# A change to a kernel

A Trainium2 kernel in Tile. Each change is traced through the code before it is run; then its result is given, and at the end why.

## The inputs

From the reference program:

~~~python
kernel_name = 'mk_recurrent_d2_jaxref_r8_9585d6'
~~~

The reference program's inputs, by name, type and shape:

~~~text
L0_attn_x: float32 [4, 512, 128]
L0_attn_Wq: float32 [128, 1024]
L0_attn_Wk: float32 [128, 1024]
L0_attn_Wv: float32 [128, 1024]
L0_attn_Wo: float32 [1024, 128]
L0_attn_betas: float32 [1, 16, 1, 64]
L0_attn_memory0: float32 [1, 16, 64, 64]
L0_attn_z0: float32 [1, 16, 1, 64]
L0_ffn_Wr: float32 [128, 8]
L0_ffn_Wg: float32 [8, 128, 64]
L0_ffn_Wu: float32 [8, 128, 64]
L0_ffn_Wd: float32 [8, 64, 128]
L0_ffn_Sg: float32 [128, 128]
L0_ffn_Su: float32 [128, 128]
L0_ffn_Sd: float32 [128, 128]
L0_ffn_expert_bias: float32 [8]
L1_attn_Wq: float32 [128, 128]
L1_attn_bq: float32 [128]
L1_attn_Wk: float32 [128, 128]
L1_attn_bk: float32 [128]
L1_attn_Wv: float32 [128, 128]
L1_attn_bv: float32 [128]
L1_attn_Wo: float32 [128, 128]
L1_attn_bo: float32 [128]
L1_attn_phase_modulators: float32 [16, 16]
L1_attn_interference_weights: float32 [16]
L1_ffn_wg1: float32 [128, 32]
L1_ffn_bg1: float32 [32]
L1_ffn_wg2: float32 [32, 8]
L1_ffn_w_in: float32 [8, 128, 256]
L1_ffn_w_out: float32 [8, 256, 128]
~~~

## The kernel

This version passes the check below. Parts that the changes do not touch are left out, as marked.

~~~python
import math
from contextlib import ExitStack
import numpy as np
import concourse.bass as bass
import concourse.tile as tile
from concourse import bass_isa, mybir
from concourse.masks import make_identity
from concourse._compat import with_exitstack
F32 = mybir.dt.float32
I32 = mybir.dt.int32
BF16 = mybir.dt.bfloat16
U32 = mybir.dt.uint32
AF = mybir.ActivationFunctionType
ALU = mybir.AluOpType
AX = mybir.AxisListType
PSUM = bass.MemoryType.PSUM
P = 128
B, S, D = 4, 512, 128
NT = 16
EPS = 1e-5
H0, DK, LSEG = 16, 64, 64
NEG = -1e30
SUM_MIN, SUM_MAX = 1e-25, 1e30
CUT = 600.0
NE, F0 = 8, 64
HF, G1 = 256, 32
H1, D1, WL = 16, 8, 16
WC = 8
KERR = 2.7e-18 * 1000000.0
SCALE1 = 1.0 / math.sqrt(D1)
COS_IS_ONE = 2.0**-13
A = 0.325
LIMIT = 0.65
NF = 3
POLY = 6
STRIP = 50
ROWS1 = 65
MEET = (((0, 0), (0, 1), (1, 0), (1, 1)), ((0, 2), (2, 0), (1, 2), (2, 1)))
MAGIC = 1.5 * 2.0**23
TWO_PI = 6.283185
def channel_weights():
    s = LIMIT * np.cos((np.arange(161) + 0.5) * np.pi / 161)
    a = (1 - np.cos((np.arange(81) + 0.5) * np.pi / 81)) / 2
    parts = [np.exp(f * A * s) for f in (1, 2, 3)] + [s * s, s, np.ones_like(s)]
    c = np.linalg.lstsq(np.stack(parts, 1), np.exp(np.outer(s, a)), rcond=1e-15)[0]
    return np.polynomial.chebyshev.chebfit(2 * a - 1, c.T, POLY).T
def bc(ap, axis, n):
    shape = list(ap.shape)
    return ap.unsqueeze(axis).to_broadcast(shape[:axis] + [n] + shape[axis:])
class Kernel:
    def __init__(self, ctx, tc, ins, out):
        self.ctx, self.tc, self.nc, self.i, self.out = ctx, tc, tc.nc, ins, out
    def tiles_of(self, x, n):
        b, g, p = n // 4, (n // 2) % 2, n % 2
        return x[b].rearrange("(g q p t) d -> g p q t d", g=2, q=32, p=2, t=4)[g, p]
    def load_first(self, pool, pool_attn):
# ... lines 57 to 60 left out
        self.wr = pool.tile([P, NE], F32, name="wr")
        nc.gpsimd.dma_start(out=self.wr, in_=i["L0_ffn_Wr"])
        self.ebias = pool.tile([P, NE], F32, name="ebias")
        nc.gpsimd.dma_start(out=self.ebias, in_=i["L0_ffn_expert_bias"].partition_broadcast(P))
        self.sg = pool.tile([P, 128], F32, name="sg")
        nc.gpsimd.dma_start(out=self.sg, in_=i["L0_ffn_Sg"])
        self.su = pool.tile([P, 128], F32, name="su")
        nc.gpsimd.dma_start(out=self.su, in_=i["L0_ffn_Su"])
        self.sd = pool.tile([P, D], F32, name="sd")
        nc.gpsimd.dma_start(out=self.sd, in_=i["L0_ffn_Sd"])
        self.wg = pool.tile([P, NE, F0], F32, name="wg")
        nc.sync.dma_start(out=self.wg, in_=i["L0_ffn_Wg"].rearrange("e d f -> d e f"))
        self.wu = pool.tile([P, NE, F0], F32, name="wu")
        nc.sync.dma_start(out=self.wu, in_=i["L0_ffn_Wu"].rearrange("e d f -> d e f"))
        self.wd = pool.tile([P, NE // 2, D], F32, name="wd")
# ... lines 76 to 79 left out
        for w in ("Wq", "Wk", "Wv"):
            t = pool_attn.tile([P, H0 * DK], F32, name=f"l0{w}")
            nc.sync.dma_start(out=t, in_=i[f"L0_attn_{w}"])
            self.wqkv.append(t)
        self.wo = pool_attn.tile([P, H0, D], F32, name="l0wo")
# ... lines 85 to 89 left out
        be = i["L0_attn_betas"][0, :, 0].rearrange("(hp a p) v -> a p hp v", a=2, p=2)
        self.gate = pool_attn.tile([P, 4, 2, DK], F32, name="gate")
# ... lines 92 to 97 left out
    def load_memory(self, pool):
# ... lines 99 to 102 left out
        for k in range(3):
            t = pool.tile([P, 4, 2, 2, DK + 1], F32, name=f"mz{k}")
# ... lines 105 to 111 left out
        self.cap = pool.tile([P, 2, LSEG], F32, name="cap")
# ... lines 113 to 120 left out
    def load_memory_any(self, pool):
        nc, i = self.nc, self.i
        self.mz0 = pool.tile([P, 4, 2, DK + 1], F32, name="mz0")
# ... lines 124 to 130 left out
        self.mask = pool.tile([P, LSEG], F32, name="mask")
# ... lines 132 to 138 left out
    def load_second_any(self, pool, keep):
        nc, i = self.nc, self.i
        for w in ("q", "k"):
            t = pool.tile([P, 4, 4, 32], F32, name=f"l1w{w}")
# ... lines 143 to 146 left out
            bt = pool.tile([P, 4], F32, name=f"l1b{w}")
# ... lines 148 to 152 left out
        self.wv = pool.tile([P, D], F32, name="l1wv")
        nc.sync.dma_start(out=self.wv, in_=i["L1_attn_Wv"])
        self.bv = pool.tile([P, D], F32, name="l1bv")
        nc.gpsimd.dma_start(out=self.bv, in_=i["L1_attn_bv"].partition_broadcast(P))
        self.w1["o"] = keep.tile([P, D], F32, name="l1wo")
        nc.sync.dma_start(out=self.w1["o"], in_=i["L1_attn_Wo"])
    def load_second(self, pool):
        nc, i = self.nc, self.i
        self.w1, self.b1, self.wt, self.bt = {}, {}, {}, {}
        for w in ("q", "k", "v"):
            self.w1[w] = pool.tile([P, D], F32, name=f"l1w{w}")
            nc.sync.dma_start(out=self.w1[w], in_=i[f"L1_attn_W{w}"])
            flat = pool.tile([P, D], F32, name=f"l1b{w}f")
            nc.gpsimd.dma_start(out=flat, in_=i[f"L1_attn_b{w}"].partition_broadcast(P))
            self.wt[w] = pool.tile([P, D], F32, name=f"l1w{w}t")
            self.bt[w] = pool.tile([P, D], F32, name=f"l1b{w}t")
# ... lines 169 to 173 left out
            if w != "v":
                self.b1[w] = pool.tile([P, 1], F32, name=f"l1b{w}")
                nc.gpsimd.dma_start(out=self.b1[w], in_=i[f"L1_attn_b{w}"].unsqueeze(1))
        self.b1["o"] = pool.tile([P, D], F32, name="l1bo")
        nc.gpsimd.dma_start(out=self.b1["o"], in_=i["L1_attn_bo"].partition_broadcast(P))
        self.pm = pool.tile([P, WL, H1], F32, name="pm")
# ... lines 180 to 182 left out
        self.iw = pool.tile([P, WL], F32, name="iw")
# ... lines 184 to 186 left out
        self.pm_hw = pool.tile([P, 2], F32, name="pm_hw")
        self.iw_hw = pool.tile([P, 1], F32, name="iw_hw")
        phases = i["L1_attn_phase_modulators"].rearrange("w (q m o) -> o q w m", o=2, q=4)
        self.wo_rep = pool.tile([P, 4, D], F32, name="wo_rep")
# ... lines 191 to 202 left out
    def load_experts(self, pool):
        nc, i = self.nc, self.i
        self.wg1 = pool.tile([P, G1], F32, name="wg1")
        nc.gpsimd.dma_start(out=self.wg1, in_=i["L1_ffn_wg1"])
        self.bg1 = pool.tile([G1, 1], F32, name="bg1")
        nc.gpsimd.dma_start(out=self.bg1, in_=i["L1_ffn_bg1"].unsqueeze(1))
        self.wg2 = pool.tile([G1, NE], F32, name="wg2")
        nc.gpsimd.dma_start(out=self.wg2, in_=i["L1_ffn_wg2"])
        self.w_in = pool.tile([P, NE, HF], F32, name="w_in")
        nc.sync.dma_start(out=self.w_in, in_=i["L1_ffn_w_in"].rearrange("e d h -> d e h"))
        self.w_out = pool.tile([P, NE, 2, D], F32, name="w_out")
# ... lines 214 to 217 left out
    def layernorm(self, pool, psum, layer):
        nc = self.nc
        mv = pool.tile([P, NT, 2], F32, name=f"mv{layer}")
        for n in range(NT):
            st = pool.tile([P, 6], F32, name=f"st{layer}_{n}", tag="st", bufs=3)
            nc.vector.bn_stats(st, self.x[:, n, :])
            nc.vector.bn_aggr(mv[:, n, :], st)
        rstd = pool.tile([P, NT], F32, name=f"rstd{layer}")
        nc.scalar.activation(rstd, mv[:, :, 1], AF.Sqrt, bias=self.eps)
        nc.vector.reciprocal(rstd, rstd)
        xnT = self.top.tile([P, NT, P], F32, name=f"xnT{layer}", tag="xnT")
        for b in range(B):
            pt = psum.tile([P, 4, P], F32, name=f"lnt{layer}_{b}", tag="t", bufs=2)
            for k in range(4):
                n = b * 4 + k
                xn = pool.tile([P, D], F32, name=f"xn{layer}_{n}", tag="xn", bufs=4)
# ... lines 234 to 240 left out
    def top_two(self, pool, vals, layer):
        nc = self.nc
        top = pool.tile([P, NT, 8], F32, name=f"top{layer}")
        idx = pool.tile([P, NT, 8], U32, name=f"idx{layer}")
# ... lines 245 to 247 left out
        idf = pool.tile([P, NT, 2], F32, name=f"idf{layer}")
        nc.vector.tensor_copy(idf, idx[:, :, 0:2])
        at = []
        for k in range(2):
            m = pool.tile([P, NT, NE], F32, name=f"at{layer}_{k}")
# ... lines 253 to 257 left out
    def pin(self, ins):
        return self.tc.keep_in_program_order(ins)
    def mm1(self, *args, **kw):
        return self.pin(self.nc.tensor.matmul(*args, **kw))
    def act1(self, *args, **kw):
        return self.pin(self.nc.scalar.activation(*args, **kw))
    def vec1(self, ins):
        return self.pin(ins)
    def ffn0(self, xnT):
        nc, tc = self.nc, self.tc
        g0 = self.top.tile([P, NT, D], F32, name="g0", tag="g")
        with tc.tile_pool(name="f0", bufs=1) as pool, tc.tile_pool(
            name="f0p", bufs=1, space=PSUM
        ) as psum:
            lp = psum.tile([P, NT, NE], F32, name="lp0", tag="sh")
# ... lines 273 to 276 left out
            lg = pool.tile([P, NT, NE], F32, name="lg0")
            nc.vector.tensor_tensor(lg, lp, bc(self.ebias, 1, NT), ALU.add)
            top, at = self.top_two(pool, lg, 0)
            ex = pool.tile([P, NT], F32, name="ex")
            nc.vector.tensor_tensor(ex, top[:, :, 1], top[:, :, 0], ALU.subtract)
            nc.scalar.activation(ex, ex, AF.Exp)
            p1 = pool.tile([P, NT], F32, name="p1")
            nc.vector.tensor_scalar_add(p1, ex, 1.0)
            nc.vector.reciprocal(p1, p1)
            p2 = pool.tile([P, NT], F32, name="p2")
            nc.vector.tensor_mul(p2, ex, p1)
            rw = pool.tile([P, NT, NE], F32, name="rw")
# ... lines 289 to 291 left out
            for b in range(B):
                toks = xnT[:, b * 4 : b * 4 + 4, :]
                def glu(w_gate, w_up, name):
                    pg = psum.tile([P, 4, P], F32, name=f"pg{name}", tag="pg", bufs=2)
                    pu = psum.tile([P, 4, P], F32, name=f"pu{name}", tag="pu", bufs=2)
                    nc.tensor.matmul(pg, lhsT=w_gate, rhs=toks, start=True, stop=True)
                    nc.tensor.matmul(pu, lhsT=w_up, rhs=toks, start=True, stop=True)
                    h = pool.tile([P, 4, P], F32, name=f"h{name}", tag="h", bufs=3)
                    nc.scalar.activation(h, pg, AF.Silu)
                    nc.vector.tensor_mul(h, h, pu)
                    return h
                acc = pool.tile([P, 4, D], F32, name=f"acc0_{b}", tag="acc", bufs=2)
                h = glu(self.sg, self.su, f"s{b}")
                sh = psum.tile([P, 4, D], F32, name=f"sh{b}", tag="sh")
# ... lines 306 to 310 left out
                for j in range(NE // 2):
# ... lines 312 to 316 left out
                    for r in range(2):
                        e, half = 2 * j + r, slice(r * 64, r * 64 + 64)
                        eo = psum.tile([P, 4, D], F32, name=f"eo{b}_{e}", tag=f"eo{r}")
# ... lines 320 to 332 left out
    def attn0(self, xnT, g0):
        nc, tc = self.nc, self.tc
        halves = [slice(0, 64), slice(64, 128)]
        self.sums0 = self.late.tile([P, 2, 2, 4], F32, name="sums0")
        nc.vector.memset(self.sums0, 1.0)
        with tc.tile_pool(name="a0", bufs=2) as pool, tc.tile_pool(
            name="a0p", bufs=1, space=PSUM
        ) as psum:
            nc.scalar.activation(self.gate, self.gate, AF.Sigmoid)
            gate2 = pool.tile([P, 4, 2, DK], F32, name="gate2", bufs=1)
            nc.vector.tensor_scalar(gate2, self.gate, -1.0, 1.0, ALU.mult, ALU.add)
            vone = []
            for k in range(3):
                t = pool.tile([P, 4, 2, DK + 1], F32, name=f"vone{k}", bufs=1)
# ... lines 347 to 349 left out
            def wide(name):
                return psum.tile([P, 2, S], F32, name=name, tag="w", bufs=3)
            def narrow(name):
                return psum.tile([P, S], F32, name=name, tag="t", bufs=2)
            def project(h):
                if h >= 2 * B:
                    return []
                qkv[h] = dst = [
                    pool.tile([P, 32, 64], F32, name=f"pj{h}_{wi}", tag=f"pj{wi}")
# ... lines 359 to 377 left out
            def blocks(n, w):
                s = n % 4
                return qkv[n // 4][w][:, s * 8 : s * 8 + 8, :]
            def scores(n):
# ... lines 382 to 391 left out
                e = pool.tile([P, 2, 4, P], F32, name=f"E{n}", tag="E")
# ... lines 393 to 399 left out
            def last(n):
                return n % 8 == 7
            def elu_exp(n, w):
                t = pool.tile([P, 8, 64], F32, name=f"elu{w}{n}", tag=f"elu{w}")
                self.vec1(nc.vector.tensor_scalar_min(t, blocks(n, w), 0.0))
                self.act1(t, t, AF.Exp)
                seg[n][w] = t
            def elu(n, w):
                t = seg[n][w]
                self.vec1(nc.vector.scalar_tensor_tensor(
                    t, blocks(n, w), 0.0, t, ALU.max, ALU.add
                ))
            def key_sums(n):
                z = pool.tile([P, 8], F32, name=f"zs{n}", tag="zs")
                self.vec1(nc.vector.tensor_reduce(z, seg[n][1], AX.X, ALU.add))
                seg[n]["z"] = z
            def turn(n, src, name):
                ps = narrow(f"{name}{n}").rearrange("p (hp c) -> p hp c", hp=4)
                for hp in range(4):
                    self.pin(nc.tensor.transpose(
                        ps[:, hp], src[:, 2 * hp : 2 * hp + 2, :].rearrange("d a j -> d (a j)"),
                        self.ident,
                    ))
                return ps.rearrange("p hp (x d) -> p hp x d", x=2)
            def keys(n):
                t = pool.tile([P, 4, 2, DK], F32, name=f"sk{n}", tag="sk")
                self.act1(t, turn(n, seg[n][1], "pk"), AF.Copy)
                seg[n]["sk"] = t
            def values(n):
                t = vone[n % 3]
                self.act1(t[:, :, :, 0:DK], turn(n, blocks(n, 2), "pv"), AF.Copy)
            def heads(ps):
                return ps[:, :, 0 : 4 * (DK + 1)].rearrange("p x (y v) -> p x y v", v=DK + 1)
            def over(t):
                return t.rearrange("p (x hp) y d -> p x (hp y) d", x=2)
            def divided(ps, t, r, sums):
                self.vec1(nc.vector.reciprocal(r, sums))
                self.vec1(nc.vector.tensor_tensor(
                    over(t), heads(ps)[:, :, :, 0:DK], bc(r, 3, DK), ALU.mult
                ))
            def memory(n):
# ... lines 441 to 450 left out
                t = seg[n]["t1"] = pool.tile([P, 4, 2, DK], F32, name=f"t1{n}", tag="t1")
                r = pool.tile([P, 2, 4], F32, name=f"rm{n}", tag="rm")
# ... lines 453 to 479 left out
            def attend(n):
# ... lines 481 to 489 left out
                sums = pool.tile([P, 2, 4], F32, name=f"rd{n}", tag="rd")
# ... lines 491 to 495 left out
                t = pool.tile([P, 4, 2, DK], F32, name=f"t2{n}", tag="t2")
# ... lines 497 to 500 left out
            def attended(n):
                if n % 4 == 0:
                    attT[n // 4] = pool.tile([P, 4, 4, P], F32, name=f"attT{n}", tag="attT")
                ps = narrow(f"pa{n}").rearrange("p (hp c) -> p hp c", hp=4)
                for hp in range(4):
                    self.pin(nc.tensor.transpose(
                        ps[:, hp, :], seg[n]["att"][:, hp].rearrange("i p v -> i (p v)"),
                        self.ident,
                    ))
                self.act1(attT[n // 4][:, n % 4], ps, AF.Copy)
            def output(h):
# ... lines 512 to 520 left out
                sg = pool.tile([P, 2, D], F32, name=f"sg{h}", tag="sg")
# ... lines 522 to 569 left out
    def ffn1(self, xnT, between=()):
        nc, tc = self.nc, self.tc
        between = list(between)
        g1 = self.top.tile([P, NT, D], F32, name="g1", tag="g")
        with tc.tile_pool(name="f1", bufs=1) as pool, tc.tile_pool(
            name="f1p", bufs=1, space=PSUM
        ) as psum:
            lp = psum.tile([P, NT, NE], F32, name="lp1", tag="lp")
            for b in range(B):
                pg = psum.tile([P, 4, P], F32, name=f"pgr{b}", tag="ph", bufs=3)
# ... lines 580 to 583 left out
                gT = pool.tile([G1, 4, P], F32, name=f"gT{b}", tag="gT", bufs=2)
# ... lines 585 to 590 left out
            pb = pool.tile([P, NT, NE], F32, name="pb")
            sm = pool.tile([P, NT], F32, name="sm")
# ... lines 593 to 599 left out
            gw = pool.tile([P, NT, NE], F32, name="gw")
# ... lines 601 to 603 left out
            acc = pool.tile([P, NT, D], F32, name="acc1")
            done = None
            for b in range(B):
                toks = xnT[:, b * 4 : b * 4 + 4, :]
                for e in range(NE):
# ... lines 609 to 611 left out
                    h = pool.tile([P, 2, 4, P], F32, name=f"h1_{b}_{e}", tag="h", bufs=3)
                    for c in range(2):
                        ph = psum.tile([P, 4, P], F32, name=f"ph{b}_{e}_{c}", tag="ph", bufs=3)
# ... lines 615 to 619 left out
                    eo = psum.tile([P, 4, D], F32, name=f"eo1_{b}_{e}", tag="eo", bufs=3)
# ... lines 621 to 642 left out
    def cos_turns(self, out, turns, tmp):
        nc = self.nc
        nc.vector.tensor_scalar(tmp, turns, 0.25, MAGIC, ALU.add, ALU.add)
        nc.vector.scalar_tensor_tensor(tmp, tmp, MAGIC, turns, ALU.subtract, ALU.subtract)
        nc.scalar.activation(out, tmp, AF.Sin, bias=self.half_pi[: out.shape[0]], scale=-TWO_PI)
    def scales1(self, pool, keep):
        nc = self.nc
        nc.vector.tensor_scalar_mul(self.pm, self.pm, 1.0 / (2.0 * math.pi))
        tmp = pool.tile([P, WL, H1], F32, name="pmt")
        self.cos_turns(self.pm, self.pm, tmp)
        self.scl = keep.tile([P, H1, WL], F32, name="scl")
        nc.vector.scalar_tensor_tensor(
            self.scl.rearrange("p h w -> p w h"), self.pm, SCALE1, self.pm, ALU.mult, ALU.mult
        )
        nc.vector.tensor_scalar_mul(self.iw, self.iw, 1.0 / WL)
    def chebyshev(self, pool, a2, name):
        nc = self.nc
        rows, n = a2.shape
        t = pool.tile([rows, POLY + 1, n], F32, name=f"t{name}")
        nc.vector.memset(t[:, 0], 1.0)
        nc.vector.tensor_scalar_add(t[:, 1], a2, -1.0)
        for k in range(2, POLY + 1):
            nc.vector.scalar_tensor_tensor(
                t[:, k], t[:, 1], 2.0, t[:, k - 1], ALU.mult, ALU.mult
            )
            nc.vector.tensor_sub(t[:, k], t[:, k], t[:, k - 2])
        return t
    def mixing1(self, pool, keep):
        nc = self.nc
        w = channel_weights()
        self.to_den = keep.tile([P, 2, 4, 4, WL], F32, name="to_den")
        self.to_mix = keep.tile([P, 2, 2, 4, 32], F32, name="to_mix")
        nc.gpsimd.memset(self.to_mix, 0.0)
        self.diag = keep.tile([P, 4, 4], F32, name="diag")
        r = pool.tile([P, 1], F32, name="r")
# ... lines 678 to 682 left out
        of = {}
        for each in (32, WL, D1):
            m = pool.tile([P, 4], F32, name=f"of{each}")
            nc.gpsimd.memset(m, 1.0)
            for at in range(0, P, each * 4):
                part = m[at : at + each * 4]
                nc.gpsimd.affine_select(
                    out=part, in_=part, pattern=[[-each, 4]], compare_op=ALU.is_ge, fill=0.0,
                    base=0, channel_multiplier=1,
                )
                nc.gpsimd.affine_select(
                    out=part, in_=part, pattern=[[each, 4]], compare_op=ALU.is_ge, fill=0.0,
                    base=each - 1, channel_multiplier=-1,
                )
            of[each] = m
        self.count = keep.tile([P, 4, 4], F32, name="count")
        nc.gpsimd.memset(self.count, 0.0)
        nc.gpsimd.memset(self.count[64:65, 2], 1.0)
        nc.vector.tensor_scalar_mul(self.count[0:32, 1], of[D1][0:32], SCALE1)
        nc.vector.tensor_scalar_mul(self.count[32:64, 0], of[D1][32:64], SCALE1**2)
        for at in range(0, P, 32):
            rows = slice(at, at + 32)
            nc.vector.tensor_scalar_mul(
                self.count[rows, 3], of[D1][rows], SCALE1**2 * (1.0 if at == 96 else 2.0)
            )
        cw = pool.tile([P, 6, POLY + 1], F32, name="cw")
# ... lines 709 to 711 left out
        a2 = pool.tile([P, H1 * WL], F32, name="a2")
        nc.vector.tensor_scalar_mul(a2, self.scl.rearrange("p h w -> p (h w)"), 2.0 / SCALE1)
        t = self.chebyshev(pool, a2, "hw")
        for x in range(2):
            own = pool.tile([P, POLY + 1], F32, name=f"own{x}")
            for j in range(3):
                sel = pool.tile([P, 1], F32, name=f"sel{x}_{j}")
# ... lines 719 to 721 left out
                else:
                    nc.vector.scalar_tensor_tensor(
                        own, cw[:, 3 * x + j], sel, own, ALU.mult, ALU.add
                    )
            acc = pool.tile([P, H1 * WL], F32, name=f"acc_{x}")
            nc.vector.tensor_scalar_mul(acc, t[:, 0], own[:, 0:1])
            for k in range(1, POLY + 1):
                nc.vector.scalar_tensor_tensor(
                    acc, t[:, k], own[:, k : k + 1], acc, ALU.mult, ALU.add
                )
            nc.vector.tensor_tensor(
                self.to_den[:, x], acc.rearrange("p (q u w) -> p u q w", u=4, q=4),
                bc(bc(of[32], 1, 4), 3, WL), ALU.mult,
            )
        turns = pool.tile([P, 2], F32, name="turns")
        nc.vector.tensor_scalar_mul(turns, self.pm_hw, 1.0 / (2.0 * math.pi))
        tmp = pool.tile([P, 2], F32, name="turns_t")
        self.cos_turns(turns, turns, tmp)
        b2 = pool.tile([P, 2], F32, name="b2")
        nc.vector.scalar_tensor_tensor(b2, turns, 2.0, turns, ALU.mult, ALU.mult)
        t = self.chebyshev(pool, b2, "u")
        c = pool.tile([P, 6, 2], F32, name="c6")
        part = pool.tile([P, 6, 2], F32, name="c6p")
        for k in range(POLY + 1):
            nc.vector.tensor_tensor(
                part if k else c, bc(cw[:, :, k], 2, 2), bc(t[:, k], 1, 6), ALU.mult
            )
            if k:
                nc.vector.tensor_add(c, c, part)
        nc.vector.tensor_scalar(c, c, self.iw_hw, 1.0 / WL, ALU.mult, ALU.mult)
        for x in range(2):
            for j in range(3):
                ch = pool.tile([P, 2, 4], F32, name=f"ch{x}_{j}")
                nc.vector.tensor_tensor(
                    ch, bc(c[:, 3 * x + j], 2, 4), bc(of[WL], 1, 2), ALU.mult
                )
                nc.vector.tensor_copy(
                    self.to_mix[:, x, :, :, 9 * j : 9 * j + D1], bc(ch, 3, D1)
                )
    def begin1(self):
        nc, keep = self.nc, self.keep1
        self.bounds = keep.tile([P, 2 * B * H1 + 2], F32, name="bounds")
        self.feat = keep.tile([P, 16, ROWS1 + P], F32, name="feat")
        nc.gpsimd.memset(self.feat[:, :, ROWS1 - 1 : ROWS1], 1.0)
        self.sets1 = []
        for k in range(2):
            strip = keep.tile([P, 4, H1, STRIP], F32, name=f"strip{k}")
            nc.gpsimd.memset(strip, 0.0)
            nc.gpsimd.memset(strip[:, :, :, 26:27], 1.0)
            lin = keep.tile([P, 2, 4, 4, 32], F32, name=f"lin{k}")
            nc.gpsimd.memset(lin, 0.0)
            self.sets1.append((strip, lin))
        self.rows1 = keep.tile([P, 4, S], F32, name="rows1")
        nc.gpsimd.memset(self.rows1[64:65], 1.0)
        self.rows2 = keep.tile([P, 4, S], F32, name="rows2")
        self.now1, self.banks1, self.inv1, self.prod1 = {}, {}, {}, {}
    def prepare1(self, b, xnT):
        nc, pool, psum = self.nc, self.a1q, self.a1qp
        toks = xnT[:, b * 4 : b * 4 + 4, :]
        strip, lin = self.sets1[b % 2]
        norms = self.bounds[:, 0 : 2 * B * H1].rearrange("p (a b h) -> p a b h", a=2, b=B)
        now = self.now1[b] = {"strip": strip, "lin": lin}
        def tokens(w):
            def pe():
                ps = psum.tile([P, 4, D], F32, name=f"pt{w}{b}", tag="prep")
                for k in range(4):
                    self.mm1(
                        ps[:, k, :], lhsT=xnT[:, b * 4 + k, :], rhs=self.wt[w],
                        start=True, stop=True,
                    )
                return ps
            def rest(ps):
                if w == "v":
                    self.vec1(nc.vector.tensor_tensor(
                        strip[:, :, :, 18:26], ps.rearrange("p k (h d) -> p k h d", d=D1),
                        bc(self.bt[w].rearrange("p (h d) -> p h d", d=D1), 1, 4), ALU.add,
                    ))
                    return
                t = pool.tile([P, 4 * H1, D1], F32, name=f"tok{w}{b}", tag="tok")
                self.vec1(nc.vector.tensor_tensor(
                    t.rearrange("p (k h) d -> p k (h d)", k=4), ps, bc(self.bt[w], 1, 4), ALU.add
                ))
                sq = pool.tile([P, 4 * H1, D1], F32, name=f"tsq{w}{b}", tag="tsq")
                nc.gpsimd.tensor_mul(sq, t, t)
                size = pool.tile([P, 4, H1], F32, name=f"size{w}{b}", tag="size")
                self.vec1(nc.vector.tensor_reduce(
                    size.rearrange("p k h -> p (k h)"), sq, AX.X, ALU.add
                ))
                self.vec1(nc.vector.tensor_reduce(
                    norms[:, int(w == "k"), b], size.rearrange("p k h -> p h k"), AX.X, ALU.max
                ))
                if w == "q":
                    return
                fours = "p (g r) d -> p g (r d)"
                nc.gpsimd.tensor_copy(self.feat[:, :, 0:32], t.rearrange(fours, r=4))
                nc.gpsimd.tensor_copy(self.feat[:, :, 32:64], sq.rearrange(fours, r=4))
                twice = pool.tile([P, 4 * H1, 2 * D1], F32, name=f"twice{b}", tag="twice")
                for k in range(2):
                    nc.gpsimd.tensor_copy(twice[:, :, k * D1 : (k + 1) * D1], t)
                for d in range(1, 5):
                    at = ROWS1 + 32 * (d - 1)
                    nc.gpsimd.tensor_mul(
                        self.feat[:, :, at : at + 32].rearrange("p g (r d) -> p g r d", r=4),
                        t.rearrange("p (g r) d -> p g r d", r=4),
                        twice[:, :, d : d + D1].rearrange("p (g r) d -> p g r d", r=4),
                    )
            return pe, rest
        def project(w):
            def pe():
                ps = psum.tile([P, S], F32, name=f"pj{w}{b}", tag="prep")
                self.mm1(ps, lhsT=self.w1[w], rhs=toks, start=True, stop=True)
                return ps
            def rest(ps):
                t = pool.tile([P, S], F32, name=f"{w}T{b}", tag="qT")
                self.act1(t, ps, AF.Identity, bias=self.b1[w])
                if w == "q":
                    dram = now["dram"] = self.a1d.tile(
                        [H1, 2 * D1, S], F32, name=f"qd{b}", tag="qd"
                    )
                    for k in range(2):
                        nc.sync.dma_start(out=dram[:, k * D1 : (k + 1) * D1, :], in_=t)
                dram = now["parts" + w] = self.a1d.tile(
                    [H1, 2, 4, D1, S], BF16, name=f"{w}d{b}", tag=f"{w}d"
                )
                for k in range(3):
                    part = pool.tile([P, S], BF16, name=f"part{w}{b}_{k}", tag=f"part{k}")
                    self.vec1(nc.vector.tensor_copy(part, t))
                    if k < 2:
                        nc.gpsimd.tensor_sub(t, t, part)
                    for x in range(2):
                        for i, pair in enumerate(MEET[x]):
                            if pair[w == "k"] == k:
                                nc.sync.dma_start(out=dram[:, x, i], in_=part)
            return pe, rest
        def forms(m):
            def pe():
                ps = psum.tile([P, 2, 4, 9], F32, name=f"pl{b}_{m}", tag="prep")
                for x, (at, rows) in enumerate(((0, ROWS1), (ROWS1, P))):
                    for k in range(4):
                        self.mm1(
                            ps[:rows, x], lhsT=self.feat[:, k * 4 + m, at : at + rows],
                            rhs=strip[:, k, 4 * m : 4 * m + 4, 18:27],
                            start=(k == 0), stop=(k == 3),
                        )
                return ps
            def rest(ps):
                for slot in range(3):
                    self.vec1(nc.vector.tensor_tensor(
                        lin[:ROWS1, 0, m, :, 9 * slot : 9 * slot + 9], ps[:ROWS1, 0],
                        bc(self.count[:ROWS1, slot], 2, 9), ALU.mult,
                    ))
                self.vec1(nc.vector.tensor_tensor(
                    lin[:, 1, m, :, 0:9], ps[:, 1], bc(self.count[:, 3], 2, 9), ALU.mult
                ))
            return pe, rest
# ... lines 877 to 880 left out
    def operands1(self, b, m):
        nc, now = self.nc, self.now1[b]
        for w in ("q", "k"):
            src = now["parts" + w].rearrange("(r m) x i d s -> m x r (i d) s", m=4)[m]
            for x in range(2):
                t = self.a1q.tile([P, S], BF16, name=f"{w}{x}_{b}_{m}", tag=f"{w}{x}", bufs=3)
                nc.sync.dma_start(out=t, in_=src[x])
                now[w, x, m] = t
    def features1(self, b, m):
# ... lines 890 to 892 left out
        for k in range(2):
            nc.sync.dma_start(out=one[k * 32 : k * 32 + 32], in_=src[:, 0:D1])
        nc.gpsimd.tensor_mul(one[32:64], one[32:64], one[32:64])
        other = self.a1q.tile([P, S], F32, name=f"other{b}_{m}", tag="other", bufs=1)
        for d in range(1, 5):
            rows = slice(d * 32 - 32, d * 32)
            nc.sync.dma_start(out=two[rows], in_=src[:, d : d + D1])
            nc.sync.dma_start(out=other[rows], in_=src[:, 0:D1])
        nc.gpsimd.tensor_mul(two, two, other)
    def bank1(self, b, m):
        now, psum = self.now1[b], self.a1p
        def pe():
            ps = psum.tile([P, S], F32, name=f"b1_{b}_{m}", tag="mix", bufs=2)
            for x, (rows, t) in enumerate(((ROWS1, self.rows1), (P, self.rows2))):
                self.mm1(
                    ps, lhsT=now["lin"][:rows, x, m].rearrange("p r d -> p (r d)"),
                    rhs=t[:rows, m], start=(x == 0), stop=(x == 1),
                )
            return ps
        def rest(ps):
            t = self.a1.tile([P, S], F32, name=f"bank1_{b}_{m}", tag="bank1", bufs=3)
            self.act1(t, ps, AF.Copy)
            self.banks1[b, m, 1] = t
        return pe, rest
    def sums1(self, b, mm):
        psum = self.a1p
        def pe():
            ps = psum.tile([P, S], F32, name=f"den{b}_{mm}", tag="mix", bufs=2)
            for x in range(2):
                for o in range(2):
                    m = 2 * mm + o
                    self.mm1(
                        ps[o * 64 : o * 64 + 64],
                        lhsT=self.to_den[:, x, m].rearrange("p q w -> p (q w)"),
                        rhs=self.banks1[b, m, x], start=(x == 0), stop=(x == 1),
                    )
            return ps
        def rest(ps):
            t = self.a1.tile([P, S], F32, name=f"inv{b}_{mm}", tag="inv", bufs=1)
            self.vec1(self.nc.vector.reciprocal(t, ps))
            self.inv1[b, mm] = t
        return pe, rest
    def quotients1(self, b, mm, x):
        psum = self.a1p
        def pe():
            out = []
            for o in range(2):
                ps = psum.tile([P, S], F32, name=f"mix{b}_{mm}_{x}_{o}", tag="mix", bufs=2)
                rows = slice(o * 64, o * 64 + 64)
                self.mm1(
                    ps, lhsT=self.to_mix[rows, x, mm].rearrange("p q r -> p (q r)"),
                    rhs=self.inv1[b, mm][rows], start=True, stop=True,
                )
                out.append(ps)
            return out
        def rest(out):
            for o in range(2):
                m = 2 * mm + o
                t = self.a1.tile([P, S], F32, name=f"pr{b}_{m}_{x}", tag=f"pr{x}", bufs=4 - 2 * x)
                self.vec1(self.nc.vector.tensor_mul(t, self.banks1[b, m, x], out[o]))
                if x == 0:
                    self.prod1[b, m] = t
                else:
                    self.nc.gpsimd.tensor_add(self.prod1[b, m], self.prod1[b, m], t)
        return pe, rest
    def output1(self, b, g1):
        nc, psum = self.nc, self.a1p
        def pe():
            po = psum.tile([P, 4, D], F32, name=f"po1_{b}", tag="mix", bufs=2)
            for k in range(4):
                for m in range(4):
                    self.mm1(
                        po[:, k, :], lhsT=self.prod1[b, m][:, k * P : (k + 1) * P],
                        rhs=self.wo_rep[:, m], start=(m == 0), stop=(m == 3),
                    )
            return po
        def rest(po):
            y = self.a1.tile([P, 4, D], F32, name=f"y{b}", tag="pr1", bufs=2)
            self.vec1(nc.vector.tensor_tensor(y, po, bc(self.b1["o"], 1, 4), ALU.add))
            nc.gpsimd.tensor_mul(y, y, g1[:, b * 4 : b * 4 + 4, :])
            nc.gpsimd.tensor_add(y, y, self.x[:, b * 4 : b * 4 + 4, :])
            for k in range(4):
                nc.sync.dma_start(out=self.tiles_of(self.out, b * 4 + k), in_=y[:, k])
        return pe, rest
    def attn1(self, xnT, g1):
        nc, tc = self.nc, self.tc
        flag = self.late.tile([P, 1], I32, name="flag")
        with tc.tile_pool(name="a1", bufs=2) as self.a1, tc.tile_pool(
            name="a1p", bufs=1, space=PSUM
        ) as self.a1p:
            pool, psum = self.a1, self.a1p
            def scores(i):
                b, m, k = i // 16, i // 4 % 4, i % 4
                now = self.now1[b]
                out = [
                    psum.tile([P, 2, S], F32, name=f"s{i}_{pair}", tag="s", bufs=2)
# ... lines 989 to 999 left out
            def function(i, f, src):
                out = []
                for pair in range(2):
                    t = pool.tile([P, 2, S], F32, name=f"e{f}_{i}_{pair}", tag=f"e{f}", bufs=4)
                    if f == 0:
                        self.act1(t, src[pair], AF.Exp, scale=SCALE1 * A)
                    elif f == 1:
                        self.act1(t, src[pair], AF.Square)
                    else:
                        self.vec1(nc.vector.tensor_mul(t, src[0][pair], src[1][pair]))
                    out.append(t)
                return out
            def over_keys(i, f, ex):
                b, m, k = i // 16, i // 4 % 4, i % 4
                if k == 0 and f == 0:
                    self.acc = psum.tile([P, S], F32, name=f"acc{b}_{m}", tag="acc")
                at = 18 - 9 * f
                for r in range(4):
                    self.mm1(
                        self.acc[r * 32 : r * 32 + 32],
                        lhsT=self.now1[b]["strip"][:, k, m * 4 + r, at : at + 32],
                        rhs=ex[r // 2][:, r % 2],
                        start=(k == 0 and f == 0), stop=(k == 3 and f == 2),
                    )
            def bank0(i):
                t = pool.tile([P, S], F32, name=f"bank0_{i}", tag="bank0", bufs=3)
                self.vec1(nc.vector.tensor_copy(t, self.acc))
                self.banks1[(i - 4) // 16, (i - 4) // 4 % 4, 0] = t
            def mixing(b, t):
                if t in (1, 3, 5, 9) and b == 0:
                    return None
                return {
                    1: lambda: self.sums1(b - 1, 1), 3: lambda: self.quotients1(b - 1, 1, 0),
                    5: lambda: self.quotients1(b - 1, 1, 1), 9: lambda: self.output1(b - 1, g1),
                    7: lambda: self.bank1(b, 0), 8: lambda: self.bank1(b, 1),
                    10: lambda: self.sums1(b, 0), 12: lambda: self.quotients1(b, 0, 0),
                    13: lambda: self.bank1(b, 2), 14: lambda: self.quotients1(b, 0, 1),
                    15: lambda: self.bank1(b, 3),
                }.get(t, lambda: None)()
# ... lines 1039 to 1088 left out
            every = keep.tile([P, nb + 2], F32, name="every")
            nc.gpsimd.partition_all_reduce(every, bounds, P, bass_isa.ReduceOp.max)
            big = keep.tile([P, B * H1], F32, name="big")
            nc.vector.tensor_mul(big, every[:, 0 : B * H1], every[:, B * H1 : nb])
            most = keep.tile([P, 1], F32, name="most")
            nc.vector.tensor_reduce(most, big, AX.X, ALU.max)
            bad = keep.tile([P, 3], F32, name="bad")
# ... lines 1096 to 1103 left out
    def attn0_any(self, xnT, g0):
        nc, tc = self.nc, self.tc
        with tc.tile_pool(name="a0c", bufs=2) as pool, tc.tile_pool(
            name="a0cp", bufs=2, space=PSUM
        ) as psum:
            nc.scalar.activation(self.gate, self.gate, AF.Sigmoid)
            vone = []
            for k in range(3):
                t = pool.tile([P, 4, 2, DK + 1], F32, name=f"vone{k}", bufs=1)
# ... lines 1113 to 1115 left out
            for b in range(B):
                mz = self.mz0
                for g in range(2):
                    qT, kT, vT, sqT = self.project0_any(pool, psum, xnT, b, g)
                    attT = pool.tile([P, 4, 4, P], F32, name=f"attT{b}_{g}", tag="attT")
# ... lines 1121 to 1127 left out
                    for p in range(2):
                        n, half = b * 4 + g * 2 + p, slice(p * 64, p * 64 + 64)
                        po = psum.tile([P, D], F32, name=f"po{n}", tag="proj")
# ... lines 1131 to 1135 left out
                        sg = pool.tile([P, D], F32, name=f"sg{n}", tag="sg")
                        nc.vector.tensor_mul(sg, po, g0[:, n, :])
                        nc.vector.tensor_add(self.x[:, n, :], self.x[:, n, :], sg)
    def project0_any(self, pool, psum, xnT, b, g):
        nc = self.nc
        outs = []
        for wi, w in enumerate(self.wqkv):
            dst = pool.tile([P, 32, 64], F32, name=f"pj{b}_{g}_{wi}", tag=f"pj{wi}")
            view = dst.rearrange("d k (t c) -> d (k t) c", c=16)
            for cq in range(4):
                ps = psum.tile([P, 4, P], F32, name=f"pp{b}_{g}_{wi}_{cq}", tag="proj")
# ... lines 1147 to 1161 left out
        sq = pool.tile([P, 32, 64], F32, name=f"sq{b}_{g}", tag="sq")
# ... lines 1163 to 1166 left out
    def segment0_any(self, pool, psum, name, s, qT, kT, vT, sqT, attT, mz, vone, last):
        nc = self.nc
        halves = [slice(0, 64), slice(64, 128)]
        sc = psum.tile([P, 8, 64], F32, name=f"sc{name}", tag="sd")
# ... lines 1171 to 1176 left out
        pr = pool.tile([P, 8, 64], F32, name=f"pr{name}", tag="pr")
# ... lines 1178 to 1180 left out
        nmx = pool.tile([P, 8], F32, name=f"nmx{name}", tag="nmx")
# ... lines 1182 to 1184 left out
        den = pool.tile([P, 8], F32, name=f"den{name}", tag="den")
# ... lines 1186 to 1188 left out
        pk = psum.tile([P, 4, 2, 64], F32, name=f"pk{name}", tag="t")
# ... lines 1190 to 1195 left out
        if not last:
            sk = pool.tile([P, 4, 2, 64], F32, name=f"sk{name}", tag="sk")
# ... lines 1198 to 1200 left out
        pv = psum.tile([P, 4, 2, 64], F32, name=f"pv{name}", tag="t")
# ... lines 1202 to 1208 left out
        t2 = pool.tile([P, 4, 2, DK], F32, name=f"t2{name}", tag="t2")
        for p in range(2):
            mm = psum.tile([P, 4, DK + 1], F32, name=f"mm{name}_{p}", tag=f"m{p}", bufs=1)
# ... lines 1212 to 1217 left out
            rm = pool.tile([P, 4], F32, name=f"rm{name}_{p}", tag="rm")
            nc.vector.reciprocal(rm, mm[:, :, DK])
            nc.vector.tensor_mul(t2[:, :, p, :], mm[:, :, 0:DK], bc(rm, 2, DK))
        if not last:
            new = pool.tile([P, 4, 2, DK + 1], F32, name=f"mz{name}", tag="mz")
            for a in range(2):
                mu = psum.tile([P, 4, DK + 1], F32, name=f"mu{name}_{a}", tag=f"m{a}", bufs=1)
# ... lines 1225 to 1233 left out
        pp = psum.tile([P, 4, 2, 64], F32, name=f"pt{name}", tag="t")
# ... lines 1235 to 1240 left out
        prT = pool.tile([P, 4, 2, 64], F32, name=f"prT{name}", tag="prT")
        nc.scalar.copy(prT, pp)
        dot = psum.tile([P, 4, 2, DK], F32, name=f"dot{name}", tag="sd")
# ... lines 1244 to 1250 left out
        att = pool.tile([P, 4, 2, DK], F32, name=f"att{name}", tag="att")
# ... lines 1252 to 1254 left out
        pa = psum.tile([P, 4, P], F32, name=f"pa{name}", tag="t")
# ... lines 1256 to 1261 left out
    def project1_any(self, xnT, keep):
        nc, tc = self.nc, self.tc
        self.qk = {}
        with tc.tile_pool(name="p1", bufs=1) as pool, tc.tile_pool(
            name="p1p", bufs=1, space=PSUM
        ) as psum:
            for w in ("q", "k"):
                t = keep.tile([P, 4, NT, P], F32, name=f"l1{w}T")
                for u in range(4):
                    for b in range(B):
                        ps = psum.tile([P, 4, P], F32, name=f"pq{w}_{u}_{b}", tag="pq", bufs=4)
# ... lines 1273 to 1281 left out
            self.v = keep.tile([P, NT, D], F32, name="l1v")
            for b in range(B):
                ps = psum.tile([P, 4, D], F32, name=f"pv1_{b}", tag="pv", bufs=2)
# ... lines 1285 to 1292 left out
    def attn1_any(self, g1):
        nc, tc = self.nc, self.tc
        tag = "c"
        with tc.tile_pool(name=f"a1{tag}", bufs=2) as pool, tc.tile_pool(
            name=f"a1p{tag}", bufs=2, space=PSUM
        ) as psum:
            for b in range(B):
                for qt in range(4):
                    n = b * 4 + qt
                    comb = pool.tile([P, D], F32, name=f"comb{tag}{n}", tag="comb")
                    for h in range(H1):
                        self.head1(pool, psum, f"{tag}{n}_{h}", n, b, h, comb)
                    pc = psum.tile([P, P], F32, name=f"pc{tag}{n}", tag="o")
                    nc.tensor.transpose(pc, comb, self.ident)
                    cT = pool.tile([P, P], F32, name=f"cT{tag}{n}", tag="cT")
                    nc.vector.tensor_copy(cT, pc)
                    po = psum.tile([P, D], F32, name=f"po1{tag}{n}", tag="o")
                    nc.tensor.matmul(po, lhsT=cT, rhs=self.w1["o"], start=True, stop=True)
                    y = pool.tile([P, D], F32, name=f"y{tag}{n}", tag="y")
# ... lines 1312 to 1315 left out
    def head1(self, pool, psum, name, n, b, h, comb):
        nc = self.nc
        u, rows = h // 4, slice((h % 4) * 32, (h % 4) * 32 + D1)
        ps = psum.tile([P, S], F32, name=f"s{name}", tag="s")
# ... lines 1320 to 1323 left out
        acc = pool.tile([P, S], F32, name=f"acc{name}", tag="acc")
        for w0 in range(0, WL, WC):
            part = f"{name}_{w0}"
            ex = pool.tile([P, WC, S], F32, name=f"ex{part}", tag="ex", bufs=3)
            den = pool.tile([P, WC], F32, name=f"den{part}", tag="den")
            scl = self.scl[:, h, w0 : w0 + WC]
            nc.vector.tensor_tensor(ex, bc(ps, 1, WC), bc(scl, 2, S), ALU.mult)
            tu = pool.tile([P, WC, S], F32, name=f"tu{part}", tag="tu", bufs=1)
            tm = pool.tile([P, WC, S], F32, name=f"tm{part}", tag="tm", bufs=1)
# ... lines 1333 to 1337 left out
            nmx = pool.tile([P, WC], F32, name=f"nmx{part}", tag="nmxc")
# ... lines 1339 to 1353 left out
        pt = psum.tile([P, 4, P], F32, name=f"pt{name}", tag="pt")
        for k in range(4):
            nc.tensor.transpose(pt[:, k, :], acc[:, k * P : (k + 1) * P], self.ident)
        aT = pool.tile([P, 4, P], F32, name=f"aT{name}", tag="aT")
        nc.scalar.copy(aT, pt)
        pav = psum.tile([P, D1], F32, name=f"pav{name}", tag="o")
# ... lines 1360 to 1366 left out
    def run(self):
        nc, tc, ctx = self.nc, self.tc, self.ctx
        self.top = ctx.enter_context(tc.tile_pool(name="top", bufs=1))
        self.eps = self.top.tile([P, 1], F32, name="eps")
        nc.vector.memset(self.eps, EPS)
        self.half_pi = self.top.tile([P, 1], F32, name="half_pi")
        nc.vector.memset(self.half_pi, math.pi / 2.0)
        self.ident = self.top.tile([P, P], F32, name="ident")
        make_identity(nc, self.ident)
        self.iota = self.top.tile([P, NE], F32, name="iota")
# ... lines 1377 to 1380 left out
        self.x = self.top.tile([P, NT, D], F32, name="x")
        late = self.late = ctx.enter_context(tc.tile_pool(name="late", bufs=1))
        with tc.tile_pool(name="wf1", bufs=1) as wf1:
            with tc.tile_pool(name="w0", bufs=1) as w0:
                with tc.tile_pool(name="wf0", bufs=1) as wf0:
# ... lines 1386 to 1389 left out
                    with tc.tile_pool(name="ln0", bufs=1) as pool, tc.tile_pool(
# ... lines 1391 to 1393 left out
                    with tc.tile_pool(name="mx", bufs=1) as mx:
# ... lines 1395 to 1398 left out
            with tc.tile_pool(name="ln1", bufs=1) as pool, tc.tile_pool(
# ... lines 1400 to 1403 left out
            keep, prep, prepp, dram = (
                tc.tile_pool(name="a1k", bufs=1, side="right"),
                tc.tile_pool(name="a1q", bufs=1, side="right"),
                tc.tile_pool(name="a1qp", bufs=1, space=PSUM, side="right"),
                tc.tile_pool(name="a1d", bufs=2, space=bass.MemoryType.DRAM),
# ... lines 1409 to 1423 left out
    def run_any(self):
        tc = self.tc
        with tc.tile_pool(name="wf1c", bufs=1) as wf1:
            self.load_experts(wf1)
            with tc.tile_pool(name="w0c", bufs=1) as w0:
                self.load_first(w0, w0)
                self.load_memory_any(w0)
                with tc.tile_pool(name="ln2", bufs=1) as pool, tc.tile_pool(
# ... lines 1432 to 1436 left out
            with tc.tile_pool(name="ln3", bufs=1) as pool, tc.tile_pool(
# ... lines 1438 to 1441 left out
        with tc.tile_pool(name="keep", bufs=1) as keep:
            with tc.tile_pool(name="l2c", bufs=1) as pool:
# ... lines 1444 to 1447 left out
def kernel_body(ctx: ExitStack, tc: tile.TileContext, ins: dict, out: bass.AP):
    Kernel(ctx, tc, ins, out).run()
_OUTS = [((4, 512, 128), "float32")]
def kernel(**inputs):
# ... lines 1452 to 1456 left out
    for name in inputs:
        a = _np.ascontiguousarray(inputs[name])
        arrays[f"in_{name}_dram"] = a
        args[name] = nc.dram_tensor(
# ... lines 1461 to 1463 left out
    out = nc.dram_tensor(
# ... lines 1465 to 1471 left out
~~~

## The check

Each version is built for the chip and then run in the instruction-level simulator with its race detector on. The run must end, and the outputs must be finite and agree with the reference within bounds. A version can fail by a data race, a semaphore race, a deadlock, NaN or inf, wrong values, a read of memory that it has not written, or a refusal by the build. The simulator fills memory that was never written with NaN and refuses most reads of bytes that still belong to an earlier tile. Tile gives a tile its slot at its first write; tiles of one tag take their slots in the order in which the code first writes them, while other ready work may be reordered; a deadlock over slots is found when the kernel is built.

## Change 1, to the kernel above

~~~diff
--- before.py
+++ after.py
@@ -797,9 +797,12 @@
                         bc(self.bt[w].rearrange("p (h d) -> p h d", d=D1), 1, 4), ALU.add,
                     ))
                     return
-                t = pool.tile([P, 4 * H1, D1], F32, name=f"tok{w}{b}", tag="tok")
+                twice = pool.tile([P, 4 * H1, 2 * D1], F32, name=f"tok{w}{b}", tag="tok")
+                t = twice[:, :, 0:D1]
                 self.vec1(nc.vector.tensor_tensor(
-                    t.rearrange("p (k h) d -> p k (h d)", k=4), ps, bc(self.bt[w], 1, 4), ALU.add
+                    t.rearrange("p (k h) d -> p k h d", k=4),
+                    ps.rearrange("p k (h d) -> p k h d", d=D1),
+                    bc(self.bt[w].rearrange("p (h d) -> p h d", d=D1), 1, 4), ALU.add,
                 ))
                 sq = pool.tile([P, 4 * H1, D1], F32, name=f"tsq{w}{b}", tag="tsq")
                 nc.gpsimd.tensor_mul(sq, t, t)
@@ -812,12 +815,15 @@
                 ))
                 if w == "q":
                     return
-                fours = "p (g r) d -> p g (r d)"
-                nc.gpsimd.tensor_copy(self.feat[:, :, 0:32], t.rearrange(fours, r=4))
-                nc.gpsimd.tensor_copy(self.feat[:, :, 32:64], sq.rearrange(fours, r=4))
-                twice = pool.tile([P, 4 * H1, 2 * D1], F32, name=f"twice{b}", tag="twice")
-                for k in range(2):
-                    nc.gpsimd.tensor_copy(twice[:, :, k * D1 : (k + 1) * D1], t)
+                fours = "p (g r) d -> p g r d"
+                nc.gpsimd.tensor_copy(
+                    self.feat[:, :, 0:32].rearrange("p g (r d) -> p g r d", r=4),
+                    t.rearrange(fours, r=4),
+                )
+                nc.gpsimd.tensor_copy(
+                    self.feat[:, :, 32:64], sq.rearrange("p (g r) d -> p g (r d)", r=4)
+                )
+                nc.gpsimd.tensor_copy(twice[:, :, D1 : 2 * D1], t)
                 for d in range(1, 5):
                     at = ROWS1 + 32 * (d - 1)
                     nc.gpsimd.tensor_mul(
@@ -845,9 +851,11 @@
                 )
                 for k in range(3):
                     part = pool.tile([P, S], BF16, name=f"part{w}{b}_{k}", tag=f"part{k}")
-                    self.vec1(nc.vector.tensor_copy(part, t))
+                    nc.gpsimd.tensor_copy(part, t)
                     if k < 2:
-                        nc.gpsimd.tensor_sub(t, t, part)
+                        left = pool.tile([P, S], F32, name=f"left{w}{b}_{k}", tag="left", bufs=2)
+                        nc.gpsimd.tensor_sub(left, t, part)
+                        t = left
                     for x in range(2):
                         for i, pair in enumerate(MEET[x]):
                             if pair[w == "k"] == k:
~~~

### Trace

1. Hunks in diff order.
 - Hunk 1: tag `tok` in the pool behind `self.a1q` grows from [P, 64, 8] to [P, 64, 16] F32. `t` becomes its first eight columns, and the bias add uses four-dimensional views.
 - Hunk 2: the `feat` copy of `t` becomes four-dimensional, tag `twice` goes, and one GpSimd copy fills columns 8 to 15.
 - Hunk 3: the bf16 split moves from a pinned VectorE copy to GpSimd. The in-place subtraction becomes a write into tag `left`, two slots of [P, 512] F32.

2. Hunk 1, shapes. `t = twice[:, :, 0:D1]` is [128, 64, 8] with steps 16 and 1. Split as `p (k h) d -> p k h d` with k=4, it is [128, 4, 16, 8] with steps 256, 16, 1. `ps` is [128, 4, 128], and its split with d=8 gives [128, 4, 16, 8]. The bias `bt` is [128, 128], split to [128, 16, 8], and `bc(..., 1, 4)` gives [128, 4, 16, 8]. All three agree. Element (k, h, d) takes projection column 8h+d and bias 8h+d, as the old grouped form did. VectorE reads one PSUM tensor and one SBUF tensor, so the Trainium skill's limit of one PSUM tensor input (PSUM page) holds.

3. Would any remaining use of `t` need dims that no longer merge? `nc.gpsimd.tensor_mul(sq, t, t)` takes [128, 64, 8] on every side, and `sq` stays contiguous. `size` is reduced from `sq`, and `norms` from `size`. The old `fours` grouped `(r d)`, which step 16 would not allow on `t`; the new one keeps r and d apart. The grouped form survives only on `sq`, which is contiguous. No such use is left.

4. Hunk 2, the `feat` copy. The output `self.feat[:, :, 0:32]` split with r=4 is [128, 16, 4, 8], steps 193, 8, 1. The input is [128, 16, 4, 8], steps 64, 16, 1. Row 4g+r goes to feature column 8r+d of group g, the old place. Both operands are SBUF, with three free dims, the rank the kept `tensor_mul` into `feat` already uses.

5. Is every column of `twice` written before the shifted reads? For w="k", VectorE writes columns 0 to 7, then GpSimd writes 8 to 15 from `t`. The reads `twice[:, :, d : d + D1]` cover 1..8 at d=1 and 4..11 at d=4. All are written, and column 8+j equals column j as before. For w="q" the second half stays unwritten, but `if w == "q": return` comes before any read of it. For "v" the return comes before the tile exists. The copy reads 0..7 and writes 8..15, so it does not overlap itself. Each Q7 core stays on its own 16 partitions in these elementwise operations, so the GPSIMD page's cross-core hazard does not apply; the VectorE to GpSimd edge is Tile's own tracking.

6. Does the single `tok` slot now live longer and catch the pinned VectorE writes? Previously `t` was also an input of the d=1..4 multiplications, so the key tile was already held until d=4. The next query tile waits for the same GpSimd instruction as before. No new wait arises there.

7. Hunk 3, values. k=0: part0 = bf16(T), left0 = T - part0. k=1: part1 = bf16(left0), left1 = left0 - part1. k=2: part2 = bf16(left1), with no subtraction. `t = left` rebinds the local of `rest`, so each round reads the previous remainder. The query DMAs into `dram` take the original `t` before the loop, and that tile is now never overwritten. Any rounding of the cast is captured by the next remainder. GpSimd touches only SBUF here, since `t` was already evacuated by ScalarE.

8. Slots of `left`: sequence 0 writes q_0 (slot A), q_1 (B), k_0, k_1. k_0 reuses A after q's part1 copy and left1 subtraction. k_1 reuses B after q's part2 copy. Those readers precede in the code and depend on nothing later; the copies wait for part slots as before. The later `qT` tile, one slot, waits for the DMAs of `t`, the part0 copy and the first subtraction, again all earlier. For a middle sequence, q_0 waits on the prior k_0's readers. Could GpSimd now stall behind a part slot while holding something a pinned engine needs? The part copies left the pinned VectorE order, which removes an ordering edge there; no cycle appears in the printed lines. The last sequence has no successor.

9. Space, since the pool gains 4096 (`left`) + 2048 (`tok`) - 4096 (`twice`) = 2048 bytes per partition. Printed allocations at the `attn1` peak, small tiles rounded up to 32 bytes:
 - `a1`: e0..e2 49152, banks 12288, inv 2048, pr0 8192, pr1 4096: 75776.
 - `a1q` after: 4096+2048+256+2048+3072+4096+12288+2048 = 29952.
 - `begin1`: 544+12352+25600+8192+16384 = 63072.
 - mixing constants and `scl`: 5248. Bounds check tiles, two slots each: 1728.
 - `load_second` tiles with `late`: about 10016. `top`: 25184.

 The sum is 210976, against about 208 KiB in the Trainium skill's SBUF page. About 1.9 KB remains. Where `run` opens and closes some pools is left out, so this total assumes `wf1` is closed by then; with its 16 KiB the earlier version would not have fitted either.

10. Weighing: no fault was found in shapes, written bytes or ordering. The tightest point is space, with a small surplus on the printed lines. The riskiest new access is the read of `twice` columns 8..11, closed by `nc.gpsimd.tensor_copy(twice[:, :, D1 : 2 * D1], t)`. The forecast is a pass, with a build refusal for space as the main alternative.

Verdict before the run: it passes the check (chance of passing: 83 in 100).

### Result

The version passed the check.

## Why change 1 passed

A near version deadlocked:

~~~text
DeadlockException: Deadlock detected!
Tile leftk0_1_5371 (needed by I-5372, InstTensorTensor from kernel.py::857) is waiting for a slot of tag 'left' of pool 'a1q' (bufs=1); all of that tag's slots are held by leftk0_0_5364.
Tile k0_0_3_6457 (needed by I-6458, InstDMACopy from kernel.py::895) is waiting for a slot of tag 'k0' of pool 'a1q' (bufs=3); all of that tag's slots are held by k0_0_0_6068, k0_0_1_6076, k0_0_2_6246.
If the tiles on a line above must be live at the same time, raise bufs= for their tag or give some of them another tag.
  line 1475, in kernel: with tile.TileContext(nc) as tc:
~~~

From that version to this one:

~~~diff
--- before.py
+++ after.py
@@ -854,5 +854,5 @@
                     nc.gpsimd.tensor_copy(part, t)
                     if k < 2:
-                        left = pool.tile([P, S], F32, name=f"left{w}{b}_{k}", tag="left")
+                        left = pool.tile([P, S], F32, name=f"left{w}{b}_{k}", tag="left", bufs=2)
                         nc.gpsimd.tensor_sub(left, t, part)
                         t = left
~~~

The riskiest change is the split that no longer subtracts in place. The old `nc.gpsimd.tensor_sub(t, t, part)` needed no second tile. Now `nc.gpsimd.tensor_sub(left, t, part)` runs after `t = left`, so in the second trip (k=1) it reads the first remainder while writing the second. Both tiles carry tag "left", and both must be live in one instruction. The line that keeps this right is `name=f"left{w}{b}_{k}", tag="left", bufs=2)`.

The near version differs only in lacking `bufs=2`, and the message counts `bufs=1`. `leftk0_1_5371` needs a slot for `InstTensorTensor`, and `leftk0_0_5364` holds the only one. That slot is freed only after its last reader, which is the very instruction that is waiting. The rule comes from the message (tiles live at the same time need more slots) and from the code's data flow. Two slots suffice: the third trip (k=2) creates no remainder, and a later pair reuses slots whose readers come earlier.

The second message line, `k0_0_3_6457`, is likely a consequence, though not through its own data: `k0` tiles load x=0, for which `MEET[0]` names key parts 0 and 1 only, and neither needs the second remainder. The x=1 tiles of tag `k1` need part 2, which is made from `leftk0_1`. If the score matmuls (left out) read both, the three held `k0` slots cannot be freed.

On a chip. No chip run of this version is shown, and a pass in the simulator leaves that open.

The trace in hindsight. The forecast was right. Step 8 decided it, by giving consecutive remainders slots A and B, but it never said that one subtraction needs both at once; step 10 called the `twice` columns riskiest instead.

Step 8, "sequence 0 writes q_0 (slot A), q_1 (B), k_0, k_1": the near run stopped on `leftk0_1_5371` with `leftk0_0_5364` holding the sole slot, so the key split came first. The order lay in left-out lines and was a guess; the reuse argument holds with q and k exchanged.

Step 7, "Any rounding of the cast is captured by the next remainder": true for parts 0 and 1 only; part 2 has no remainder.

Step 9's sum recounts to 210976, leaving about 1,900 bytes, but rests on unseen pool lifetimes; the pass settles only that it fits.

To carry over. When an in-place update in a loop becomes a write to a fresh tile of one tag that reads the previous tile of that tag, check that the tag has at least two slots, because source and destination are live in the same instruction.
